# A change to a kernel

A Trainium2 kernel in raw Bass. Each change is traced through the code before it is run; then its result is given, and at the end why.

## The inputs

The reference program's inputs, by name, type and shape:

~~~text
x: float32 [4, 512, 512]
ctx_512: float32 [4, 512, 128]
L0_xattn_Wq: float32 [128, 128]
L0_xattn_Wk: float32 [128, 128]
L0_xattn_gamma_raw: float32 []
L0_ffn_w_gate: float32 [2048, 512]
L0_ffn_w_up: float32 [2048, 512]
L0_ffn_w_down: float32 [512, 2048]
L1_ffn_weight: bfloat16 [512, 512]
~~~

## The kernel

This version passes the check below. Parts that the changes do not touch are left out, as marked.

~~~python
from contextlib import ExitStack
import numpy as np
import concourse.bass as bass
import concourse.mybir as mybir
from concourse.alu_op_type import AluOpType as ALU
ACT = mybir.ActivationFunctionType
AX = mybir.AxisListType
F32, F16, BF16, I32 = mybir.dt.float32, mybir.dt.float16, mybir.dt.bfloat16, mybir.dt.int32
P = 128
B, S, D = 4, 512, 512
C = 128
I = 2048
NT = B * S // P
TB = S // P
KT = D // P
IT = I // P
KV, HD = 8, 16
G = 4
HEADS = KV * G
TOPK = int(S * 0.3)
TARGET = TOPK - 4.0
COUNTS = 4
MORE = 5
SHARED = NT // 2
EPS = 1e-5
R32 = 1.5 * 2.0 ** 23
QB = 128.0
SIM_SCALE = 1.0 / (np.sqrt(32.0) * 4)
PAIRS = ((0, 0), (0, 1), (1, 0), (0, 2), (2, 0), (1, 1))
KROWS = HD * len(PAIRS)
ROWS = KROWS + 3
AHEAD = 2048 + 1024 + 128
VW = 32
def words(shape, dtype):
    n = 1
    for s in shape:
        n *= s
    return n * mybir.dt.size(dtype) // 4
class Arena:
    def __init__(self, tensor, start=0):
        self.tensor, self.at = tensor, start
    def take(self, shape, dtype=F32, parts=P):
        n = words(shape, dtype)
        piece = self.tensor[0:parts, self.at:self.at + n]
        self.at += n
        if dtype != F32:
            piece = piece.bitcast(dtype)
        names = "abcd"[:len(shape)]
        if len(shape) > 1:
            piece = piece.rearrange(f"p ({' '.join(names)}) -> p {' '.join(names)}",
                                    **{n: s for n, s in zip(names, shape)})
        return piece
def program(nc, x, ctx_in, wq, wk, gamma, w_gate, w_up, w_down, w_out, eye, had, out):
    with ExitStack() as stack:
        total = 53200
        mem = stack.enter_context(nc.sbuf_tensor("mem", [P, total], F32))
        ps = stack.enter_context(nc.psum_tensor("ps", [P, 8, 512], F32))
        a = Arena(mem)
        m = dict(
            X=a.take([NT, D]),
            CTX=a.take([NT, C]),
            EYE=a.take([P]), HAD=a.take([P]), ONES=a.take([P]),
            EYEB=a.take([P], BF16),
            WGT=a.take([KT, I], BF16), WUT=a.take([KT, I], BF16), WDT=a.take([IT, D], BF16),
            WOT=a.take([KT, D], BF16),
            GAM=a.take([4]),
            WM=a.take([4]),
            XM=a.take([NT]), XQS=a.take([NT]), GS=a.take([NT]), US=a.take([NT]),
            NHALF=a.take([NT]),
            KP=a.take([3, NT * P], BF16),
            AMAX=a.take([NT]),
# ... lines 72 to 74 left out
        m["QD"] = nc.dram_tensor("q_parts", (3, D, NT * P), BF16).ap()
        m["KD"] = nc.dram_tensor("k_parts", (3, C, NT * P), BF16).ap()
# ... lines 77 to 82 left out
        m["ld"] = [stack.enter_context(nc.semaphore(f"stacks_loaded_{n}")) for n in range(4)]
# ... lines 84 to 87 left out
def round_e4m3(v, y, t, mg, o):
    v.tensor_scalar(t.bitcast(I32), y.bitcast(I32), 0x7F800000, None, ALU.bitwise_and)
    v.drain()
    v.tensor_scalar(mg, t, 2.0 ** -6, 1.5 * 2.0 ** 20, ALU.max, ALU.mult)
    v.drain()
    v.tensor_tensor(t, y, mg, ALU.add)
    v.drain()
    return v.tensor_tensor(o, t, mg, ALU.subtract)
def prepare(nc, stack, mem, base, ps, m, x, ctx_in, wq, wk, gamma, w_gate, w_up, w_down, w_out, eye, had):
    sem = lambda n: stack.enter_context(nc.semaphore(n))
    a = Arena(mem, base)
    raw = [a.take([IT * D]) for _ in range(3)]
    WO = Arena(mem, base + 3 * IT * D).take([KT, D], BF16)
    a = Arena(mem, base)
    SIM = a.take([NT, S])
    qk = Arena(mem, a.at)
    CT, QT, KTT = qk.take([NT * P]), qk.take([NT * P]), qk.take([NT * P])
    TH = a.take([NT, S])
    WQ, WK, WQT, WKT = a.take([P]), a.take([P]), a.take([P]), a.take([P])
    at = a.at
    CMP = a.take([NT, S], BF16)
    XH = Arena(mem, at).take([2, TB, S])
    SGN = a.take([S])
    KR = a.take([2, S])
# ... lines 112 to 116 left out
    BEST, PICK, IOTA = (a.take([NT, 9]) for _ in range(3))
    assert a.at <= base + 3 * IT * D
    a = Arena(mem, base + 3 * IT * D + words([KT, D], BF16))
    PART = a.take([3, 4])
    WSUM = a.take([4])
    WS = a.take([4])
    AM = a.take([2])
    st = a.take([NT, 6])
    mv = a.take([NT, 2])
    var, rstd, t0, t1 = (a.take([NT]) for _ in range(4))
    assert a.at <= mem.shape[1]
    small, late, wo_ld = sem("constants_loaded"), sem("ctx_loaded"), sem("fp8_weight_loaded")
# ... lines 129 to 135 left out
    var_ok, rs_ok, kp_ok, gam_ok, aff_ok = (sem(n) for n in ("variance_ready", "rstd_ready", "k_parts_ready", "gamma_tanh",
                                                             "scale_shift_ready"))
    def stats(v, X):
        for i in range(NT):
            v.bn_stats(st[:, i, :], X[:, i, :])
        v.drain()
        for i in range(NT):
            v.bn_aggr(mv[:, i, :], st[:, i, :])
        v.drain()
    with nc.Block() as block:
        @block.sync
        def _(sp):
# ... lines 148 to 159 left out
            for b in range(B):
                sp.dma_start(m["CTX"][:, b * TB:(b + 1) * TB, :],
                             ctx_in[b].rearrange("(t p) d -> p t d", p=P)).then_inc(late, 16)
            sp.wait_ge(late, 16 * B)
        terns = (m["WDT"].rearrange("p t o -> p (t o)"), raw[0].bitcast(BF16)[:, 0:I * D // P],
                 raw[1].bitcast(BF16)[:, 0:I * D // P])
        dests = (m["WGT"], m["WUT"], m["WDT"])
        NG = I * D // P // P // 8
        def dest(n, g):
            if n < 2:
                return dests[n][:, g // 2, (g % 2) * 1024:(g % 2) * 1024 + 1024]
            return dests[n].rearrange("p t o -> p (t o)")[:, g * 1024:(g + 1) * 1024]
        def shared(k):
            return k >= 2 * NG and k % 2 == 1
        def evacuated(eng, k):
            if shared(k):
                eng.wait_ge(ev_a, sum(shared(j) for j in range(k + 1)))
            else:
                eng.wait_ge(ev_v, sum(not shared(j) for j in range(k + 1)))
# ... lines 179 to 198 left out
        def _(pool):
            pool.memset(m["ONES"], 1.0).then_inc(small, 1)
            pool.memset(m["NHALF"], -0.5).then_inc(small, 1)
            pool.wait_ge(small, 48 + 2)
            pool.wait_ge(var_ok, 1)
            pool.tensor_tensor(rstd, var, m["NHALF"], ALU.pow).then_inc(rs_ok, 1)
            pool.wait_ge(wo_max, 1)
            pool.partition_all_reduce(AM[:, 1:2], AM[:, 0:1], P, bass.bass_isa.ReduceOp.max).then_inc(pool_max, 1)
            pool.wait_ge(aff_ok, 1)
            for i in range(NT):
                pool.tensor_scalar(m["X"][:, i, :], m["X"][:, i, :], t0[:, i:i + 1], t1[:, i:i + 1], ALU.mult, ALU.add)
        @block.tensor
        def _(pe):
            pe.wait_ge(small, 48 + 2)
            def total(n):
                pe.wait_ge(act_sum, n + 1)
                pe.matmul(ps[:, n, 0:4], m["ONES"], PART[:, n, :], start=True, stop=True).then_inc(sum_ps, 1)
            total(0)
            pe.wait_ge(wo_ok, 1)
# ... lines 218 to 222 left out
            for n in range(3):
# ... lines 224 to 226 left out
                T = terns[n]
# ... lines 228 to 242 left out
        def _(v):
# ... lines 244 to 252 left out
            v.drain()
            v.tensor_scalar(var, mv[:, :, 1], EPS, None, ALU.add).then_inc(var_ok, 1)
            v.wait_ge(wo_ld, 16)
            v.tensor_reduce(AM[:, 0:1], WO, AX.XY, ALU.max, apply_absolute_value=True).then_inc(wo_max, 1)
            v.wait_ge(gam_ok, 1)
            g = m["GAM"]
            v.tensor_scalar(g[:, 2:3], g[:, 1:2], 0.125, 0.125, ALU.mult, ALU.add)
            v.tensor_scalar(g[:, 3:4], g[:, 1:2], -0.5, 0.5, ALU.mult, ALU.add)
            v.drain()
            v.wait_ge(rs_ok, 1)
            v.tensor_scalar(t1, rstd, g[:, 3:4], None, ALU.mult)
            v.drain()
# ... lines 265 to 278 left out
            for n in range(3):
# ... lines 280 to 294 left out
                v.drain()
                v.tensor_scalar(terns[n], terns[n], 1.0, None, ALU.min).then_inc(tern, 1)
                for k in range(n * NG, (n + 1) * NG):
                    if not shared(k):
# ... lines 299 to 308 left out
    with nc.Block() as block:
        @block.sync
        def _(sp):
            sp.dma_start(WQ, wq).then_inc(gl, 16)
            sp.dma_start(WK, wk).then_inc(gl, 16)
            sp.wait_ge(gl, 32)
            sp.wait_ge(kp_ok, 1)
            sp.dma_start(m["KD"].rearrange("q c s -> c q s"), m["KP"]).then_inc(gl, 16)
            sp.wait_ge(gl, 48)
        @block.tensor
        def _(pe):
# ... lines 320 to 327 left out
            def heads(b):
                pe.wait_ge(cts, b + 1)
                if b >= 2:
                    pe.wait_ge(qks, 2 * (b - 1))
                for n, w in enumerate((WQT, WKT)):
                    pe.matmul(ps[:, 2 * (b % 2) + n, :], w, CT[:, b * S:(b + 1) * S], start=True, stop=True).then_inc(qkps, 1)
            heads(0)
            heads(1)
            for b in range(B):
                pe.wait_ge(qks, 2 * (b + 1))
                pe.wait_ge(cts, B)
                for i in range(b * TB, (b + 1) * TB):
                    if i >= 4:
                        pe.wait_ge(sim_ok, i - 3)
                    pe.matmul(ps[:, 4 + i % 4, :], QT[:, i * P:(i + 1) * P], KTT[:, b * S:(b + 1) * S],
                              start=True, stop=True).then_inc(sim_ps, 1)
                if b + 2 < B:
                    heads(b + 2)
# ... lines 346 to 360 left out
            def heads(b):
                act.wait_ge(qkps, 2 * b + 1)
                act.activation(QT[:, b * S:(b + 1) * S], ps[:, 2 * (b % 2), :], ACT.Copy, scale=float(SIM_SCALE)).then_inc(qks, 1)
                act.wait_ge(qkps, 2 * b + 2)
                act.activation(KTT[:, b * S:(b + 1) * S], ps[:, 2 * (b % 2) + 1, :], ACT.Copy).then_inc(qks, 1)
# ... lines 366 to 389 left out
        def _(pool):
            for b in range(B):
# ... lines 392 to 398 left out
                pool.drain()
                pool.tensor_tensor(m["KP"][:, 2, sl], KR[:, 0, :], m["KP"][:, 1, sl], ALU.subtract)
                ins = pool.drain()
            ins.then_inc(kp_ok, 1)
            for j in range(9):
                pool.memset(IOTA[:, :, j], float(j)).then_inc(iota_ok, 1)
            pool.wait_ge(var_ok, 2)
            pool.tensor_tensor(rstd, var, m["NHALF"], ALU.pow).then_inc(rs_ok, 1)
            pool.wait_ge(bad_ok, 1)
            pool.partition_all_reduce(bad[:, 1:2], bad[:, 0:1], P, bass.bass_isa.ReduceOp.max).then_inc(bad_ok, 1)
            pool.wait_ge(bad_ok, 3)
            pool.partition_all_reduce(bad[:, 3:4], bad[:, 2:3], P, bass.bass_isa.ReduceOp.max).then_inc(bad_ok, 1)
            for i in range(NT):
                pool.wait_ge(th, i + 1)
                pool.tensor_scalar(TH[:, i, :], TH[:, i, :], m["GAM"][:, 2:3], m["GAM"][:, 2:3],
                                   ALU.mult, ALU.add).then_inc(thf, 1)
            pool.wait_ge(var_ok, 3)
            pool.tensor_tensor(rstd, var, m["NHALF"], ALU.pow).then_inc(rs_ok, 1)
        def radix_select(v):
            ib, ic, icb, iK, iF = (q.bitcast(I32) for q in (best, cand, cbits, keep, f0))
# ... lines 419 to 421 left out
            with v.Fori(0, 32):
                v.drain()
                v.tensor_scalar(ic, ib, ibit[:, 0:1], None, ALU.bitwise_or)
                v.drain()
                v.tensor_scalar(iF, ic, -1, 31, ALU.bitwise_xor, ALU.arith_shift_right)
                v.drain()
                v.tensor_scalar(iF, iF, -2 ** 31, None, ALU.bitwise_or)
                v.drain()
                v.tensor_tensor(icb, ic, iF, ALU.bitwise_xor)
# ... lines 431 to 436 left out
                v.drain()
                v.tensor_scalar(iK, iK, ibit[:, 0:1], None, ALU.bitwise_and)
                v.drain()
                v.tensor_tensor(ib, ib, iK, ALU.bitwise_or)
                v.tensor_scalar(ibit, ibit, 1, None, ALU.logical_shift_right)
            v.drain()
            v.tensor_scalar(iF, ib, -1, 31, ALU.bitwise_xor, ALU.arith_shift_right)
            v.drain()
            v.tensor_scalar(iF, iF, -2 ** 31, None, ALU.bitwise_or)
            v.drain()
            v.tensor_tensor(icb, ib, iF, ALU.bitwise_xor)
            v.drain()
        @block.vector
        def _(v):
# ... lines 451 to 454 left out
            for i in range(NT):
                v.wait_ge(sim_ok, i + 1)
                v.bn_stats(st[:, i, :], SIM[:, i, :])
            v.drain()
            for i in range(NT):
                v.bn_aggr(mv[:, i, :], st[:, i, :])
            v.drain()
            v.tensor_scalar(var, mv[:, :, 1], 1e-30, None, ALU.add).then_inc(var_ok, 1)
            v.wait_ge(rs_ok, 2)
            v.tensor_tensor(dev, var, rstd, ALU.mult)
            v.drain()
            v.scalar_tensor_tensor(out=thr, in0=dev, scalar=0.528, in1=mv[:, :, 0], op0=ALU.mult, op1=ALU.add)
            v.tensor_scalar(dt, dev, -1.0, None, ALU.mult)
            v.memset(cold, TARGET)
            v.tensor_scalar(slo, dev, 1.0 / 600, None, ALU.mult)
            v.tensor_scalar(shi, dev, 1.0 / 40, None, ALU.mult)
            v.drain()
            def count(k, own):
# ... lines 473 to 476 left out
                if own < NT:
                    v.wait_ge(sg_ok, k + 1)
                    v.tensor_scalar(cnt[:, own:NT], signs[:, own:NT], 0.5, S / 2.0, ALU.mult, ALU.add)
                    v.drain()
                v.tensor_scalar(off, cnt, -TARGET, None, ALU.add)
                if k:
                    v.tensor_tensor(dc, cnt, cold, ALU.subtract)
                v.drain()
                v.tensor_tensor(off2, off, off, ALU.mult)
            def advance(k):
                if k:
                    v.tensor_tensor(slope, dt, dc, ALU.mult)
                    v.tensor_tensor(dc2, dc, dc, ALU.mult)
                    v.drain()
                    v.tensor_scalar(dc2, dc2, 1.0, None, ALU.max)
                    v.drain()
                    v.reciprocal(dc2, dc2)
                    v.drain()
                    v.tensor_tensor(slope, slope, dc2, ALU.mult)
                    v.drain()
                    v.tensor_tensor(slope, slope, slo, ALU.max)
                    v.drain()
                    v.tensor_tensor(slope, slope, shi, ALU.min)
                else:
                    v.tensor_scalar(slope, dev, 1.0 / 190, None, ALU.mult)
                v.drain()
                v.tensor_tensor(slope, slope, off, ALU.mult)
# ... lines 504 to 507 left out
                v.tensor_tensor(thr, thr, dt, ALU.add)
                v.tensor_scalar(dt, dt, -1.0, None, ALU.mult)
                v.drain()
            for k in range(COUNTS):
                if k < COUNTS - 1:
                    v.tensor_scalar(nthr, thr, -1.0, None, ALU.mult).then_inc(thr_ok, 1)
                    count(k, SHARED)
                    advance(k)
# ... lines 516 to 518 left out
            limit = int(np.float32(20.0).view(np.int32))
            v.tensor_reduce(bad[:, 0:1], off2, AX.X, ALU.max).then_inc(bad_ok, 1)
            v.wait_ge(bad_ok, 2)
            with v.If(v.value_load(bad[0:1, 1:2].bitcast(I32)) > limit):
# ... lines 523 to 527 left out
            v.drain()
            v.tensor_reduce(bad[:, 2:3], off2, AX.X, ALU.max).then_inc(bad_ok, 1)
            v.tensor_copy(BEST[:, :, 0], thr)
            v.tensor_scalar(rank, off, -1.0, TOPK - TARGET, ALU.mult, ALU.add)
            for i in range(NT):
                v.scalar_tensor_tensor(out=KR[:, i % 2, :], in0=CMP[:, i, :], scalar=-3e38, in1=SIM[:, i, :],
                                       op0=ALU.mult, op1=ALU.add)
                v.drain()
                v.max(BEST[:, i, 1:9], KR[:, i % 2, :])
            v.drain()
            v.wait_ge(iota_ok, 9)
# ... lines 539 to 541 left out
            v.drain()
            v.tensor_reduce(cbits, PICK, AX.X, ALU.add)
            v.drain()
            v.wait_ge(bad_ok, 4)
            with v.If(v.value_load(bad[0:1, 3:4].bitcast(I32)) > limit):
                radix_select(v)
            def masked(b):
                for i in range(b * TB, (b + 1) * TB):
                    v.wait_ge(thf, i + 1)
                    v.scalar_tensor_tensor(out=SIM[:, i, :], in0=SIM[:, i, :], scalar=cbits[:, i:i + 1],
                                           in1=TH[:, i, :], op0=ALU.is_ge, op1=ALU.mult).then_inc(ab, 1)
            def add(b):
                for i in range(b * TB, (b + 1) * TB):
                    v.wait_ge(atp, i + 1)
                    v.tensor_tensor(m["X"][:, i, :], m["X"][:, i, :], ps[:, i % 4, :], ALU.add).then_inc(xup, 1)
                v.drain()
                for i in range(b * TB, (b + 1) * TB):
                    v.bn_stats(st[:, i, :], m["X"][:, i, :])
                v.drain()
                for i in range(b * TB, (b + 1) * TB):
                    v.bn_aggr(mv[:, i, :], st[:, i, :])
                v.drain()
                v.tensor_scalar(nmean[:, b * TB:(b + 1) * TB], mv[:, b * TB:(b + 1) * TB, 0], -1.0, None, ALU.mult).then_inc(nm_ok, 1)
                if b == B - 1:
                    v.tensor_scalar(var, mv[:, :, 1], EPS, None, ALU.add).then_inc(var_ok, 1)
            def deviation(b):
                v.wait_ge(xh_ok, TB * (b + 1))
                v.tensor_reduce(mxp[:, b * TB:(b + 1) * TB], XH[:, b % 2, :, :], AX.X, ALU.max).then_inc(xr_ok, 1)
            masked(0)
            masked(1)
# ... lines 572 to 581 left out
            v.drain()
            v.wait_ge(rs_ok, 3)
            v.tensor_tensor(t0, mxp, rstd, ALU.mult)
            v.drain()
            v.tensor_scalar(t0, t0, EPS, None, ALU.max)
            v.drain()
            v.reciprocal(t1, t0)
# ... lines 589 to 592 left out
            v.drain()
            v.tensor_copy(m["XM"], mv[:, :, 0])
            v.drain()
def after(i, n):
    return not isinstance(i, int) or i >= n
def column(t, i):
    return t[:, i:i + 1] if isinstance(i, int) else t[:, bass.ds(i, 1)]
def tile(t, i):
    return t[:, i, :] if isinstance(i, int) else t[:, bass.ds(i, 1), :].rearrange("p a d -> p (a d)")
NLD = 16 * 2 * len(PAIRS)
def load_stacks(sp, m, d, b):
    for j, (qp, kp) in enumerate(PAIRS):
        rows = slice(HD * j, HD * (j + 1))
        for src, dst, w in ((m["QD"][qp], m["QS"], 2 * G * HD), (m["KD"][kp], m["KS"], 2 * HD)):
            sp.dma_start(dst[rows, d, :, :], src[w * d:w * (d + 1), bass.ds(b * S, S)]
                         .rearrange("(h r) s -> r h s", r=HD)).then_inc(m["ld"][d], 16)
def ffn(nc, stack, mem, base, ps, m):
    sem = lambda n: stack.enter_context(nc.semaphore(n))
    a = Arena(mem, base)
    XS = a.take([2, D])
    XQ = a.take([D])
    GC = a.take([2])
    QP = a.take([2, 3, KT, 2 * P], BF16)
    XQT = a.take([2, KT, P], BF16)
    SG = a.take([2, 512])
    H0, H1 = a.take([2, IT, P]), a.take([IT, P])
    ZT = a.take([2, 4, P])
    YC, HQ = a.take([4, 512]), a.take([4, 512])
    HQT = a.take([IT, P], BF16)
    ZEROS = a.take([KT, P])
    XN, XNT, XR = a.take([D]), a.take([KT, P]), a.take([KT, P])
    st, mv = a.take([6]), a.take([2])
    var, rstd, t0, t1 = (a.take([1]) for _ in range(4))
    YM = a.take([4])
    YS, C2 = a.take([1]), a.take([2])
    assert a.at <= mem.shape[1] - AHEAD, a.at
    Gp, Up, Y, Dn, TA, TBk, TC = ps[:, 0, :], ps[:, 1, :], ps[:, 2:4, :], ps[:, 4, :], ps[:, 5, :], ps[:, 6, :], ps[:, 7, :]
    names = ("x_quantised", "x_transposed_ps", "x_transposed", "gate_in_psum", "up_in_psum", "silu_ready", "inner_ready",
             "sums_by_vector", "sums_by_pool", "sums_transposed_ps", "sums_transposed", "hadamard_in_psum", "hadamard_in_sbuf",
             "inner_scale", "inner_quantised", "inner_transposed_ps", "inner_transposed", "down_in_psum", "x_updated",
             "variance", "rstd", "normal_ready", "normal_transposed_ps", "part0_ready", "parts_ready",
             "scaled_x")
    (xq_ok, xt_ps, xt_ok, g_ps, u_ps, sg_ok, in_ok, hv_ok, hp_ok, zt_ps, zt_ok, y_ps, yc_ok,
     ys_ok, hq_ok, ht_ps, ht_ok, d_ps, x_ok, var_ok, rs_ok, n_ok, n_ps, q0_ok, q_ok, xs_ok) = (sem(n) for n in names)
    qd_ok = [sem(f"parts_stored_{n}") for n in range(2)]
    FS = 56
    def steps(eng, step):
        for i in range(TB):
            step(i, i, 0, [i >= lag for lag in range(5)])
        with eng.Fori(1, B) as b:
            for t in range(TB):
                step(b * TB + t, t, b, [True] * 5)
        for i in range(NT, NT + 4):
            step(i, i % TB, B, [i - lag < NT for lag in range(5)])
    with nc.Block() as block:
        @block.sync
        def _(sp):
            for h in range(NT // 2):
                sp.wait_ge(q_ok, 2 * (h + 1))
                for q in range(3):
                    sp.dma_start(m["QD"][q, :, h * 2 * P:(h + 1) * 2 * P].rearrange("(d p) s -> p d s", p=P),
                                 QP[:, h % 2, q, :, :]).then_inc(qd_ok[h % 2], 16)
                if h == NT // 2 - 3:
                    sp.wait_ge(u_ps, 4 * NT)
                    for n in range(2):
                        sp.wait_ge(qd_ok[n], 48 * (NT // 4 - 1))
                    for d in range(4):
                        load_stacks(sp, m, d, 0)
            for n in range(2):
                sp.wait_ge(qd_ok[n], 48 * NT // 4)
        @block.scalar
        def _(act):
            def step(i, t, b, has):
                def quantise(c):
                    if c == 0:
                        act.wait_ge(ys_ok, i - 2)
                        if after(i, 4):
                            act.wait_ge(ht_ps, 4 * (i - 3))
                    act.activation(HQ[:, c, :], YC[:, c, :], ACT.Copy, bias=R32, scale=YS[:, 0:1]).then_inc(hq_ok, 1)
                if has[0]:
                    if after(i, 1):
                        act.wait_ge(xt_ps, i)
                    act.wait_ge(xs_ok, i + 1)
                    act.activation(XQ, XS[:, t % 2, :], ACT.Copy, bias=R32).then_inc(xq_ok, 1)
                if has[3]:
                    quantise(0)
                for c in range(4):
                    if has[2]:
                        act.wait_ge(zt_ps, 4 * (i - 2) + c + 1)
                        if after(i, 3) or c >= 2:
                            act.wait_ge(y_ps, 4 * (i - 2) + c - 1)
                        act.activation(ZT[:, c % 2, :, :], TBk.rearrange("p (a b) -> p a b", a=4), ACT.Copy).then_inc(zt_ok, 1)
                    if has[0]:
                        act.wait_ge(g_ps, 4 * i + c + 1)
                        if after(i, 1) or c >= 2:
                            act.wait_ge(in_ok, 4 * i + c - 1)
                        act.activation(SG[:, c % 2, :], Gp, ACT.Silu, scale=GC[:, t % 2:t % 2 + 1]).then_inc(sg_ok, 1)
                    if has[3] and c < 3:
                        quantise(c + 1)
                    if has[2]:
                        act.wait_ge(y_ps, 4 * (i - 2) + c + 1)
                        if c == 0 and has[3]:
                            act.wait_ge(hq_ok, 4 * (i - 3) + 1)
                        act.activation(YC[:, c, :], Y[:, c % 2, :], ACT.Copy).then_inc(yc_ok, 1)
                    if has[4] and c == 1:
                        if after(i, 5):
                            act.wait_ge(q_ok, i - 4)
                        act.wait_ge(n_ps, i - 3)
                        act.activation(XNT, TC.rearrange("p (a b) -> p a b", a=KT), ACT.Copy).then_inc(q0_ok, 1)
            steps(act, step)
        @block.tensor
        def _(pe):
            def step(i, t, b, has):
                if has[4]:
                    pe.wait_ge(ht_ok, 4 * (i - 3))
                    if after(i, 5):
                        pe.wait_ge(x_ok, i - 4)
                    for q in range(IT):
                        ins = pe.matmul(Dn, HQT[:, q, :], m["WDT"][:, q, :], start=q == 0, stop=q == IT - 1)
# ... lines 712 to 719 left out
                for c in range(4):
# ... lines 721 to 749 left out
                    if has[2]:
# ... lines 751 to 753 left out
                        for q in range(4):
                            ins = pe.matmul(Y[:, c % 2, q * P:(q + 1) * P], ZT[:, c % 2, q, :], m["HAD"], start=True, stop=True)
                        ins.then_inc(y_ps, 1)
                    if has[4] and c == 1:
                        pe.wait_ge(n_ok, i - 3)
                        if has[0]:
                            pe.wait_ge(xt_ok, i + 1)
                        elif after(i, 5):
                            pe.wait_ge(q0_ok, i - 4)
                        for k in range(KT):
# ... lines 764 to 766 left out
        def level(eng, lev, slot, lo, hi):
            h = 8 >> lev
            bufs = (H0[:, slot, :, lo:hi], H1[:, :, lo:hi])
            s4, d4 = (x.rearrange("p (n two h) f -> p n two h f", two=2, h=h) for x in (bufs[lev % 2], bufs[1 - lev % 2]))
            eng.tensor_tensor(d4[:, :, 0], s4[:, :, 0], s4[:, :, 1], ALU.add)
            eng.tensor_tensor(d4[:, :, 1], s4[:, :, 0], s4[:, :, 1], ALU.subtract)
            return eng.drain()
        @block.gpsimd
        def _(pool):
# ... lines 776 to 779 left out
            def step(i, t, b, has):
                if has[1]:
                    pool.wait_ge(in_ok, 4 * i)
                    level(pool, 0, (t - 1) % 2, FS, P)
                if has[4]:
                    pool.wait_ge(var_ok, i - 3)
                    pool.tensor_tensor(rstd, var, m["NHALF"][:, 0:1], ALU.pow).then_inc(rs_ok, 1)
                if has[1]:
                    for lev in (1, 2, 3):
                        ins = level(pool, lev, (t - 1) % 2, FS, P)
                    ins.then_inc(hp_ok, 1)
                if has[4]:
                    slot, cols = t // 2, slice(t % 2 * P, (t % 2 + 1) * P)
                    part = [QP[:, slot, q, :, cols] for q in range(3)]
                    if after(i, 8) and t % 2 == 0:
                        pool.wait_ge(qd_ok[slot], 48 * (b - 1))
                    pool.wait_ge(q0_ok, i - 3)
                    pool.tensor_tensor(part[0], XNT, ZEROS, ALU.add)
                    pool.drain()
                    pool.tensor_tensor(XR, XNT, part[0], ALU.subtract)
                    pool.drain()
                    pool.tensor_scalar(part[1], XR, 1.0, 0.0, ALU.mult, ALU.add)
                    pool.drain()
                    pool.tensor_tensor(part[2], XR, part[1], ALU.subtract)
                    pool.drain().then_inc(q_ok, 1)
            steps(pool, step)
        @block.vector
        def _(v):
            def step(i, t, b, has):
                if has[0]:
                    if after(i, 2):
                        v.wait_ge(sg_ok, 4 * (i - 1))
                    v.tensor_scalar(XS[:, t % 2, :], tile(m["X"], i), column(m["XM"], i), column(m["XQS"], i),
                                    ALU.subtract, ALU.mult)
                    v.tensor_copy(GC[:, t % 2:t % 2 + 1], column(m["GS"], i))
                    v.drain().then_inc(xs_ok, 1)
                if has[1]:
                    v.drain()
                    level(v, 0, (t - 1) % 2, 0, FS)
                if has[0]:
                    v.wait_ge(xt_ps, i + 1)
# ... lines 821 to 824 left out
                if has[4]:
                    X = tile(m["X"], i - 4)
                    v.wait_ge(d_ps, i - 3)
                    v.scalar_tensor_tensor(out=X, in0=Dn, scalar=C2[:, t % 2:t % 2 + 1], in1=X, op0=ALU.mult, op1=ALU.add).then_inc(x_ok, 1)
                    v.drain()
                    v.bn_stats(st, X)
                    v.drain()
                    v.bn_aggr(mv, st)
                    v.drain()
                    if after(i, 5):
                        v.wait_ge(rs_ok, i - 4)
                    v.tensor_scalar(var, mv[:, 1:2], EPS, None, ALU.add).then_inc(var_ok, 1)
                for c in range(4):
                    if has[1] and c:
                        ins = level(v, c, (t - 1) % 2, 0, FS)
                        if c == 3:
                            ins.then_inc(hv_ok, 1)
                    if has[0]:
# ... lines 843 to 846 left out
                        v.tensor_tensor(H0[:, t % 2, 4 * c:4 * c + 4, :], SG[:, c % 2, :].rearrange("p (a b) -> p a b", a=4),
                                        Up.rearrange("p (a b) -> p a b", a=4), ALU.mult).then_inc(in_ok, 1)
                    if has[4] and c == 0:
                        v.wait_ge(rs_ok, i - 3)
                        if after(i, 5):
                            v.wait_ge(n_ps, i - 4)
                        v.tensor_scalar(XN, X, mv[:, 0:1], rstd[:, 0:1], ALU.subtract, ALU.mult).then_inc(n_ok, 1)
                    if has[3]:
                        v.wait_ge(ht_ps, 4 * (i - 3) + c + 1)
                        if c == 0 and has[4]:
                            v.wait_ge(d_ps, i - 3)
                        v.tensor_scalar(HQT[:, 4 * c:4 * c + 4, :], TA.rearrange("p (a b) -> p a b", a=4),
                                        -R32, QB - 1, ALU.add, ALU.min).then_inc(ht_ok, 1)
                    if has[2]:
                        v.wait_ge(yc_ok, 4 * (i - 2) + c + 1)
                        v.tensor_reduce(YM[:, c:c + 1], YC[:, c, :], AX.X, ALU.max, apply_absolute_value=True)
                if has[2]:
                    v.drain()
                    v.tensor_reduce(t0, YM, AX.X, ALU.max)
                    v.drain()
                    v.tensor_scalar(t0, t0, column(m["US"], i - 2), EPS, ALU.mult, ALU.max)
                    v.drain()
                    v.reciprocal(t1, t0)
                    v.tensor_scalar(C2[:, t % 2:t % 2 + 1], t0, m["WM"][:, 2:3], 1.0 / QB, ALU.mult, ALU.mult)
                    v.drain()
                    if has[3]:
                        v.wait_ge(hq_ok, 4 * (i - 2))
                    v.tensor_scalar(YS, t1, column(m["US"], i - 2), QB, ALU.mult, ALU.mult).then_inc(ys_ok, 1)
            steps(v, step)
def attention(nc, stack, mem, base, ps, m):
    sem = lambda n: stack.enter_context(nc.semaphore(n))
    a = Arena(mem, base)
    PT = a.take([2 * TB, G, S])
    OT = a.take([S])
    MX = a.take([2, G, TB])
    MN = a.take([2, P], parts=TB * G)
    NM = a.take([2, 3, P], BF16, parts=TB * G)
    NR = a.take([P], parts=TB * G)
    RC = a.take([TB, G])
    AV = a.take([TB, G, HD])
    XC = a.take([TB, S])
    st, mv = a.take([TB, 6]), a.take([TB, 2])
    var = a.take([TB])
    assert a.at <= mem.shape[1] - AHEAD, a.at
    QS, KS, V, ZR, ld = m["QS"], m["KS"], m["V"], m["ZR"], m["ld"]
    SM = (ps[:, 0:2, :], ps[:, 2:4, :])
    ST = ps[:, 4:7, :]
    OUT = ps[:, 7, :]
    BANKS = ((0, 1, 2) * 5 + (1,))
    sh_ok = [sem(f"shift_loaded_{n}") for n in range(2)]
    names = ("row_scores_ps", "maxima_ready", "maxima_transposed_ps",
             "maxima_transposed", "shift_parts", "scores_in_psum", "exp_ready", "values_used", "out_in_sbuf",
             "out_transposed_ps", "quotient_ready", "x_updated_t", "value_slot", "variance4", "rstd4")
    (sm_ps, mx_ok, mt_ps, mt_ok, s_ok, st_ps, e_ok, pv_ok, o_ok, ot_ps, av_ok,
     x_ok, v_ok, var_ok, rs_ok) = (sem(n) for n in names)
    def fourth(g, b, head):
        if head:
            return [g - 4] if g >= 4 and after(b, 1) else []
        return range(TB) if g == 2 else []
    def use(g, c):
        return (g + (c + 1 if c else 0)) % 2
    NG = B * KV
    def steps(eng, step):
        for u in range(KV):
            step(u, u, 0, True, u >= 1, u >= 2, u >= 3)
        with eng.Fori(1, B) as b:
            for g in range(KV):
                step(b * KV + g, g, b, True, True, True, True)
        for u in range(NG, NG + 3):
            step(u, u % KV, B, False, u - 1 < NG, u - 2 < NG, True)
    with nc.Block() as block:
        @block.sync
        def _(sp):
            def step(u, g, b, head, shift, main, quot):
                if head and g % 2 == 0 and after(b, 1):
                    sp.wait_ge(st_ps, 32 * (b * 4 + g // 2 - 3))
                    load_stacks(sp, m, g // 2, b)
            steps(sp, step)
        @block.gpsimd
        def _(pool):
            def step(u, g, b, head, shift, main, quot):
                if head and g % 2 == 0:
                    d = g // 2
                    if after(u, 8):
                        pool.wait_ge(pv_ok, 4 * (u - 6))
                    pool.tensor_copy(V[:, d, :, :, 0:HD], m["CTX"][:, bass.ds(b * TB, TB), 2 * HD * d:2 * HD * (d + 1)]
                                     .rearrange("p t (k r) -> p t k r", k=2)).then_inc(v_ok, 1)
                if shift:
                    k = (g - 1) % 2
                    pool.wait_ge(mt_ok, u)
                    if after(u, 3):
                        pool.wait_ge(sh_ok[k], 48 * (4 * b + (g - 3) // 2 + 1))
                    pool.tensor_tensor(NM[:, k, 0, :], MN[:, k, :], ZR, ALU.add)
                    pool.drain()
                    pool.tensor_tensor(NR, MN[:, k, :], NM[:, k, 0, :], ALU.subtract)
                    pool.drain()
                    pool.tensor_tensor(NM[:, k, 1, :], NR, ZR, ALU.add)
                    pool.drain()
                    pool.tensor_tensor(NM[:, k, 2, :], NR, NM[:, k, 1, :], ALU.subtract).then_inc(s_ok, 1)
                    w, bb = (g - 1) % KV, b if g else b - 1
                    if k == 0:
                        pool.wait_ge(ld[w // 2], NLD * (bb + 1))
                    pool.wait_ge(s_ok, u)
                    pool.tensor_tensor(ZR[:, 0:1], ZR[:, 0:1], ZR[:, 0:1], ALU.add)
                    pool.drain()
                    for q in range(3):
                        pool.dma_start(QS[KROWS + q:KROWS + q + 1, w // 2, G * k:G * k + G, :], NM[:, k, q, :]).then_inc(sh_ok[k], 16)
                if quot:
                    pool.wait_ge(av_ok, u - 2)
                    kv = (g - 3) % KV
                    bb = b if g >= 3 else b - 1
                    X = m["X"][:, bass.ds(bb * TB, TB), kv * G * HD:(kv + 1) * G * HD]
                    pool.tensor_tensor(X, X, AV.rearrange("p t j r -> p t (j r)"), ALU.add).then_inc(x_ok, 1)
                if TB - 1 in fourth(g, b, head):
                    pool.wait_ge(var_ok, b)
                    pool.tensor_tensor(m["RSTD4"][:, bass.ds((b - 1) * TB, TB)], var, m["NHALF"][:, 0:TB], ALU.pow).then_inc(rs_ok, 1)
            steps(pool, step)
        @block.tensor
        def _(pe):
            def scores(u, g, b, n):
                d, k, t, j = (g - 2) % KV // 2, g % 2, n // G, n % G
                if n == 0:
                    pe.wait_ge(sh_ok[k], 48 * (4 * b + (g - 2) // 2 + 1))
                last = n - 1
                while BANKS[last % 16] != BANKS[n]:
                    last -= 1
                if last >= 0 or after(u, 3):
                    pe.wait_ge(e_ok, 16 * (u - 2) + last + 1)
                pe.matmul(ST[:, BANKS[n], :], KS[0:ROWS, d, k, t * P:(t + 1) * P],
                          QS[0:ROWS, d, G * k + j, :], start=True, stop=True).then_inc(st_ps, 1)
            def rows(u, g, b, c):
                d, k, t = g // 2, g % 2, c // 2
                if c == 0 and k == 0:
                    pe.wait_ge(ld[d], NLD * (b + 1))
                if c == 2:
                    if after(u, 1):
                        pe.wait_ge(mt_ok, u)
                elif after(u, 1) or c >= 1:
                    pe.wait_ge(mx_ok, 8 * u + (-1, 1, None, 2, 3, 4, 5, 6)[c])
                for h in range(2):
                    ins = pe.matmul(SM[use(g, c)][:, h, :], QS[0:KROWS, d, G * k + 2 * (c % 2) + h, t * P:(t + 1) * P],
                                    KS[0:KROWS, d, k, :], start=True, stop=True)
                ins.then_inc(sm_ps, 1)
            def values(w, g, b, t):
                if t == 0:
                    if g % 2 == 0:
                        pe.wait_ge(v_ok, 4 * b + g // 2 + 1)
                    if after(w, 1):
                        pe.wait_ge(av_ok, w)
                pe.wait_ge(e_ok, 16 * w + 4 * t + 4)
                for j in range(G):
                    ins = pe.matmul(OUT[VW * j:VW * (j + 1), :], V[:, g // 2, t, g % 2, :], PT[:, g % 2 * TB + t, j, :],
                                    start=t == 0, stop=t == TB - 1, skip_group_check=True)
                ins.then_inc(pv_ok, 1)
            def step(u, g, b, head, shift, main, quot):
                late = lambda t: values(u - 3, (g - 3) % KV, b if g >= 3 else b - 1, t)
                for t in range(TB):
                    for j in range(G):
                        if main:
                            scores(u, g, b, G * t + j)
                        if head and j % 2 == 0:
                            rows(u, g, b, 2 * t + j // 2)
                        if shift and t == 0 and j == 1:
                            pe.wait_ge(mx_ok, 8 * u)
                            pe.transpose(SM[use(g, 0) ^ 1][0:TB * G, 0, 0:P], MX[:, (g - 1) % 2, :, :].rearrange("p j t -> p (j t)"),
                                         m["EYE"]).then_inc(mt_ps, 1)
                        if quot and (t, j) in ((0, 1), (0, 3), (1, 1)):
                            late({(0, 1): 1, (0, 3): 2, (1, 1): 3}[t, j])
                    if quot and t == 2:
                        pe.wait_ge(o_ok, u - 2)
                        for q in range(TB):
                            ins = pe.transpose(OUT[:, q * P:(q + 1) * P], OT[:, q * P:(q + 1) * P], m["EYE"])
                        ins.then_inc(ot_ps, 1)
                if main:
                    values(u - 2, (g - 2) % KV, b if g >= 2 else b - 1, 0)
            steps(pe, step)
        @block.scalar
        def _(act):
            def step(u, g, b, head, shift, main, quot):
                if main:
                    if after(u, 4):
                        act.wait_ge(pv_ok, 4 * (u - 3))
                    for n in range(16):
                        act.wait_ge(st_ps, 16 * (u - 2) + n + 1)
                        act.activation(PT[:, g % 2 * TB + n // G, n % G, :], ST[:, BANKS[n], :], ACT.Exp, scale=HD ** -0.5).then_inc(e_ok, 1)
                        if n == 7 and quot:
                            sums_out(u)
                elif quot:
                    sums_out(u)
            def sums_out(u):
                act.wait_ge(pv_ok, 4 * (u - 2))
                if after(u, 4):
                    act.wait_ge(ot_ps, u - 3)
                act.activation(OT, OUT, ACT.Copy).then_inc(o_ok, 1)
            steps(act, step)
        @block.vector
        def _(v):
            def step(u, g, b, head, shift, main, quot):
                for c in range(8):
                    if head:
                        v.wait_ge(sm_ps, 8 * u + c + 1)
                        if c == 0 and after(u, 2):
                            v.wait_ge(mt_ps, u - 1)
                        v.tensor_reduce(MX[:, g % 2, 2 * (c % 2):2 * (c % 2) + 2, c // 2:c // 2 + 1], SM[use(g, c)], AX.X, ALU.max,
                                        negate=True).then_inc(mx_ok, 1)
                    if shift and c == 0:
                        v.wait_ge(mt_ps, u)
                        if after(u, 3):
                            v.wait_ge(s_ok, u - 2)
                        v.tensor_copy(MN[:, (g - 1) % 2, :], SM[use(g, 0) ^ 1][0:TB * G, 0, 0:P]).then_inc(mt_ok, 1)
                    if quot and c == 5:
                        v.wait_ge(ot_ps, u - 2)
                        T = OUT.rearrange("p (t j c) -> p t j c", t=TB, j=G)
                        v.reciprocal(RC, T[:, :, :, HD:HD + 1].rearrange("p t j c -> p t (j c)"))
                        v.drain()
                        if after(u, 4):
                            v.wait_ge(x_ok, u - 3)
                        v.tensor_tensor(AV, T[:, :, :, 0:HD], RC[:, :, :, None].to_broadcast([P, TB, G, HD]), ALU.mult).then_inc(av_ok, 1)
                for t in fourth(g, b, head):
                    normal(b, t)
            def normal(b, t):
                v.wait_ge(x_ok, KV * b)
                v.bn_stats(st[:, t, :], tile(m["X"], (b - 1) * TB + t))
                v.drain()
                v.bn_aggr(mv[:, t, :], st[:, t, :])
                v.drain()
                v.tensor_scalar(XC[:, t, :], tile(m["X"], (b - 1) * TB + t), mv[:, t, 0:1], None, ALU.subtract)
                if t == TB - 1:
                    v.tensor_copy(m["MEAN4"][:, bass.ds((b - 1) * TB, TB)], mv[:, :, 0])
                    v.tensor_scalar(var, mv[:, :, 1], EPS, None, ALU.add).then_inc(var_ok, 1)
                    v.drain()
                    v.tensor_reduce(m["AMAX"][:, bass.ds((b - 1) * TB, TB)], XC, AX.X, ALU.max, apply_absolute_value=True)
                    v.drain()
                    v.wait_ge(rs_ok, b)
            steps(v, step)
def fp8_product(nc, stack, mem, base, ps, m, out):
    sem = lambda n: stack.enter_context(nc.semaphore(n))
    a = Arena(mem, base)
    YV, T, MG = (a.take([4, D]) for _ in range(3))
    YQ = a.take([4, D], BF16)
    YT = a.take([2, KT, P], BF16)
    OB = a.take([2, D], BF16)
    AM, SC, BI, t0 = (a.take([NT]) for _ in range(4))
    A1, A2, SX, IX, SO = (a.take([1]) for _ in range(5))
    names = ("row_amax", "amax_of_all", "scales_ready", "scaled", "rounded", "rounded_transposed_ps", "rounded_transposed",
             "product_ps", "product_bf16", "result_ready", "stored")
    (am_ok, ax_ok, sc_ok, y_ok, r_ok, yt_ps, yt_ok, o_ps, o_ok, f_ok, stored) = (sem(n) for n in names)
    with nc.Block() as block:
        @block.gpsimd
        def _(pool):
            pool.wait_ge(am_ok, 1)
            pool.partition_all_reduce(A2, A1, P, bass.bass_isa.ReduceOp.max).then_inc(ax_ok, 1)
            for i in range(NT):
                pool.wait_ge(o_ok, i + 1)
                pool.tensor_tensor(m["X"][:, i, :], m["X"][:, i, :], OB[:, i % 2, :], ALU.add).then_inc(f_ok, 1)
        @block.vector
        def _(v):
            v.tensor_tensor(AM, m["AMAX"], m["RSTD4"], ALU.mult)
            v.drain()
            v.tensor_reduce(A1, AM, AX.X, ALU.max).then_inc(am_ok, 1)
            v.wait_ge(ax_ok, 1)
            v.tensor_scalar(SX, A2, 1.0 / 448.0, 1e-12, ALU.mult, ALU.max)
            v.drain()
            v.reciprocal(IX, SX)
            v.tensor_scalar(SO, SX, m["WM"][:, 3:4], None, ALU.mult)
            v.drain()
            v.tensor_scalar(SC, m["RSTD4"], IX, None, ALU.mult)
            v.drain()
            v.scalar_tensor_tensor(out=BI, in0=m["MEAN4"], scalar=-1.0, in1=SC, op0=ALU.mult, op1=ALU.mult).then_inc(sc_ok, 1)
            for i in range(0, NT, 2):
                v.wait_ge(y_ok, i + 2)
                if i >= 4:
                    v.wait_ge(yt_ps, i - 2)
# ... lines 1120 to 1124 left out
            def tail(i):
                act.wait_ge(yt_ps, i + 1)
                if i >= 2:
                    act.wait_ge(o_ps, i - 1)
                act.activation(YT[:, i % 2, :, :], ps[:, i % 2, :].bitcast(BF16)[:, 0:D].rearrange("p (k s) -> p k s", k=KT),
                               ACT.Copy).then_inc(yt_ok, 1)
            def product(i):
                act.wait_ge(o_ps, i + 1)
                if i >= 2:
                    act.wait_ge(f_ok, i - 1)
                act.activation(OB[:, i % 2, :], ps[:, 2 + i % 2, :], ACT.Copy, scale=SO[:, 0:1]).then_inc(o_ok, 1)
# ... lines 1136 to 1147 left out
            def transposes(i):
                pe.wait_ge(r_ok, i // 2 + 1)
                if i >= 2:
                    pe.wait_ge(yt_ok, i - 1)
                for k in range(KT):
                    ins = pe.transpose(ps[:, i % 2, :].bitcast(BF16)[:, k * P:(k + 1) * P], YQ[:, i % 4, k * P:(k + 1) * P], m["EYEB"])
                ins.then_inc(yt_ps, 1)
# ... lines 1155 to 1165 left out
        def _(sp):
            for i in range(NT):
                sp.wait_ge(f_ok, i + 1)
                sp.dma_start(out[i // TB, (i % TB) * P:(i % TB + 1) * P, :], m["X"][:, i, :]).then_inc(stored, 16)
            sp.wait_ge(stored, 16 * NT)
_INS = ["x", "ctx_512", "L0_xattn_Wq", "L0_xattn_Wk", "L0_xattn_gamma_raw", "L0_ffn_w_gate", "L0_ffn_w_up",
        "L0_ffn_w_down", "L1_ffn_weight"]
def hadamard(n):
    h = np.ones((1, 1), np.float32)
    while h.shape[0] < n:
        h = np.block([[h, h], [h, -h]])
    return h.astype(np.float32)
def kernel(**inputs):
# ... lines 1179 to 1185 left out
    args = [nc.dram_tensor(f"in_{n}", a.shape, mybir.dt.from_np(a.dtype), kind="ExternalInput").ap() for n, a in given.items()]
    out = nc.dram_tensor("out", (B, S, D), F32, kind="ExternalOutput").ap()
# ... lines 1188 to 1191 left out
~~~

## The check

Each version is built for the chip and then run in the instruction-level simulator with its race detector on. The run must end, and the outputs must be finite and agree with the reference within bounds. A version can fail by a data race, a semaphore race, a deadlock, NaN or inf, wrong values, a read of memory that it has not written, or a refusal by the build. The simulator fills memory that was never written with NaN and refuses most reads of bytes that still belong to an earlier tile. The race detector takes semaphore waits and drains, with what follows from them, as order. Queue order serves between TensorE's matmuls and transposes, except in the row-tile case below; on another engine it does not order a compute instruction's write after an earlier compute instruction's read, whatever the distance. It also counts as data races, when nothing orders them, two engines on one PSUM bank and 32-partition quadrant, reads included; two matmuls from different row tiles of one tiling mode into one bank and quadrant; and two Pool instructions in which different Q7 cores both read or both write the same 16 partitions, the cores being counted from each operand's start partition. A wait on an engine's compute instruction covers its earlier compute instructions. Most reads of SBUF or PSUM bytes last written under another tensor's name are refused, padding included.

## Change 1, to the kernel above

~~~diff
--- before.py
+++ after.py
@@ -635,7 +635,7 @@
     (xq_ok, xt_ps, xt_ok, g_ps, u_ps, sg_ok, in_ok, hv_ok, hp_ok, zt_ps, zt_ok, y_ps, yc_ok,
      ys_ok, hq_ok, ht_ps, ht_ok, d_ps, x_ok, var_ok, rs_ok, n_ok, n_ps, q0_ok, q_ok, xs_ok) = (sem(n) for n in names)
     qd_ok = [sem(f"parts_stored_{n}") for n in range(2)]
-    FS = 56
+    FS = 40
     def steps(eng, step):
         for i in range(TB):
             step(i, i, 0, [i >= lag for lag in range(5)])
@@ -884,7 +884,7 @@
     NR = a.take([P], parts=TB * G)
     RC = a.take([TB, G])
     AV = a.take([TB, G, HD])
-    XC = a.take([TB, S])
+    XC = a.take([S])
     st, mv = a.take([TB, 6]), a.take([TB, 2])
     var = a.take([TB])
     assert a.at <= mem.shape[1] - AHEAD, a.at
@@ -1010,8 +1010,8 @@
                             pe.wait_ge(mx_ok, 8 * u)
                             pe.transpose(SM[use(g, 0) ^ 1][0:TB * G, 0, 0:P], MX[:, (g - 1) % 2, :, :].rearrange("p j t -> p (j t)"),
                                          m["EYE"]).then_inc(mt_ps, 1)
-                        if quot and (t, j) in ((0, 1), (0, 3), (1, 1)):
-                            late({(0, 1): 1, (0, 3): 2, (1, 1): 3}[t, j])
+                        if quot and (t, j) in ((0, 1), (0, 3), (1, 3)):
+                            late({(0, 1): 1, (0, 3): 2, (1, 3): 3}[t, j])
                     if quot and t == 2:
                         pe.wait_ge(o_ok, u - 2)
                         for q in range(TB):
@@ -1029,7 +1029,7 @@
                     for n in range(16):
                         act.wait_ge(st_ps, 16 * (u - 2) + n + 1)
                         act.activation(PT[:, g % 2 * TB + n // G, n % G, :], ST[:, BANKS[n], :], ACT.Exp, scale=HD ** -0.5).then_inc(e_ok, 1)
-                        if n == 7 and quot:
+                        if n == 8 and quot:
                             sums_out(u)
                 elif quot:
                     sums_out(u)
@@ -1062,22 +1062,32 @@
                         if after(u, 4):
                             v.wait_ge(x_ok, u - 3)
                         v.tensor_tensor(AV, T[:, :, :, 0:HD], RC[:, :, :, None].to_broadcast([P, TB, G, HD]), ALU.mult).then_inc(av_ok, 1)
-                for t in fourth(g, b, head):
-                    normal(b, t)
-            def normal(b, t):
-                v.wait_ge(x_ok, KV * b)
-                v.bn_stats(st[:, t, :], tile(m["X"], (b - 1) * TB + t))
-                v.drain()
-                v.bn_aggr(mv[:, t, :], st[:, t, :])
-                v.drain()
-                v.tensor_scalar(XC[:, t, :], tile(m["X"], (b - 1) * TB + t), mv[:, t, 0:1], None, ALU.subtract)
-                if t == TB - 1:
-                    v.tensor_copy(m["MEAN4"][:, bass.ds((b - 1) * TB, TB)], mv[:, :, 0])
-                    v.tensor_scalar(var, mv[:, :, 1], EPS, None, ALU.add).then_inc(var_ok, 1)
-                    v.drain()
-                    v.tensor_reduce(m["AMAX"][:, bass.ds((b - 1) * TB, TB)], XC, AX.X, ALU.max, apply_absolute_value=True)
-                    v.drain()
+                    for t in fourth(g, b, head):
+                        if head:
+                            normal(b, t, c - 1)
+                        elif c == 7:
+                            for part in range(4):
+                                normal(b, t, part)
+                if TB - 1 in fourth(g, b, head):
                     v.wait_ge(rs_ok, b)
+            def normal(b, t, part):
+                X = tile(m["X"], (b - 1) * TB + t)
+                if part == 0:
+                    v.wait_ge(x_ok, KV * b)
+                    v.bn_stats(st[:, t, :], X)
+                    v.drain()
+                if part == 1:
+                    v.bn_aggr(mv[:, t, :], st[:, t, :])
+                    v.drain()
+                    if t == TB - 1:
+                        v.tensor_copy(m["MEAN4"][:, bass.ds((b - 1) * TB, TB)], mv[:, :, 0])
+                        v.tensor_scalar(var, mv[:, :, 1], EPS, None, ALU.add).then_inc(var_ok, 1)
+                if part == 2:
+                    v.tensor_scalar(XC, X, mv[:, t, 0:1], None, ALU.subtract)
+                    v.drain()
+                if part == 3:
+                    v.tensor_reduce(column(m["AMAX"], (b - 1) * TB + t), XC, AX.X, ALU.max, apply_absolute_value=True)
+                    v.drain()
             steps(v, step)
 def fp8_product(nc, stack, mem, base, ps, m, out):
     sem = lambda n: stack.enter_context(nc.semaphore(n))
~~~

### Trace

1. The diff, hunk by hunk.
- `FS = 56` becomes `FS = 40` in `ffn`: the column border between `level(v, ..., 0, FS)` and `level(pool, ..., FS, P)`, over `H0` and `H1`.
- `XC` shrinks from `[TB, S]` to `[S]`; `st`, `mv` and `var` move down by 1536 words.
- PE in `attention`: `late(3)` moves from (t, j) = (1, 1) to (1, 3); it touches `OUT` (bank 7), `pv_ok`, `e_ok`.
- ACT: `sums_out(u)` runs after n == 8 instead of n == 7; `OUT`, `OT`, `o_ok`.
- Vector: `normal` is cut into parts 0 to 3 and moved into the `for c in range(8)` loop; `wait_ge(rs_ok, b)` goes to the end of the step; `AMAX` is written one column per tile.

2. `FS`. Vector covers columns 0 to 39 and Pool 40 to 127 in every level. `level` slices `lo:hi` on the last dimension only, and the rearrange acts on the 16-entry dimension, so 40 and 88 columns are both legal. The halves stay disjoint in `H0` and `H1` for all four levels. Pool operands still start at partition 0, so each Q7 core keeps its own partitions. `hv_ok` and `hp_ok` still fire after level 3 of each side. Some PE and vector lines of the `ffn` steps are left out; every printed use of the border goes through `FS`. The arithmetic per element is unchanged. Closed.

3. Space and shape of `XC`. The arena shrinks, so its assert is safer. `a.take([S])` gives [P, 512]; `tile(...)` gives [P, 512] for a Python int and for a loop value through its rearrange; `tensor_reduce` over X then gives one element per partition, and `column(m["AMAX"], ...)` is [P, 1]. `column` takes the `bass.ds` branch inside `Fori`, the same kind of index as `tile` takes. All are SBUF fp32 operands of Vector, starting at partition 0.

4. Does moving `late(3)` and `sums_out` close a cycle? Take step u with main and quot. PE issues scores 0 to 7, with rows 0 to 3 between, then `late(3)`, then scores 8 to 11 with rows 4 and 5, and then waits `o_ok, u - 2`.
- `late(3)` waits `e_ok` at 16(u-3) + 16 = 16(u-2): the exponentials of the preceding step. Met without this step.
- Scores 6 and 7 are on banks 0 and 1, last used by n = 3 and n = 4; ACT does both before `sums_out`.
- ACT's n = 8 needs `st_ps` 16(u-2) + 9, from score 8, issued right after `late(3)`. Then `sums_out` waits `pv_ok` 4(u-2), which is the increment of `late(3)`: w = u-3, t = 3 gives 4(u-3) + 4.
- Scores 9, 10 and 11 need exponentials 6, 7 and 8. The last one is the close call: bank 2 was last used by n = 8, and the wait is 16(u-2) + 9. In ACT's code the exponential of n = 8, with its `then_inc(e_ok, 1)`, stands before `if n == 8 and quot`, so ACT passes it before it can block. No cycle.

5. Are `OUT` and `PT` still ordered? In step u, `late(1)`, `late(2)` and `late(3)` write bank 7; ACT reads it after `pv_ok` 4(u-2); PE transposes into it after `o_ok`; Vector reads after `ot_ps, u - 2`; the `values(u - 2, ..., 0)` at the step's end waits `av_ok` u-2. `late(3)` stays between the first values and the ACT read, so one engine at a time holds the bank. For `PT`, `late(3)` reads the slot of head u-3, while ACT in step u writes the slot of head u-2, the other parity. ACT's next step waits `pv_ok` 4(u-2), which covers `late(3)`. At u = 34 main is False: PE still issues all three `late` calls and ACT takes `elif quot`.

6. `normal` by hand in the loop. At b = 1, g = 4 (u = 12), `fourth` gives [0]. The calls carry part = c - 1: c = 0 gives -1 and emits no instruction, c = 1 to 4 give parts 0 to 3, c = 5 to 7 give 4 to 6 and emit none. Steps g = 5, 6, 7 take tiles 1, 2, 3. So all four parts run once per tile.

7. Can the earlier `v.wait_ge(x_ok, KV * b)` block? It now stands at c = 1 of step 12 and needs 8. Pool raises `x_ok` to u-2 in step u, hence to 8 in step 10, after `av_ok` 8, which Vector raised in step 10 at c = 5. Pool's shift work of step 10 waits `mt_ok` 10, also raised by then, and on loads whose `st_ps` condition lies in earlier heads. Nothing there needs Vector's step 12. PE's rows wait only on `mx_ok`; those reduces follow once Vector passes. For the tail, u = 34, g = 2, head False: the calls run at c == 7, after the quotient at c == 5 raised `av_ok` to 32, so Pool can reach `x_ok` 32. Had they run at c < 5 they would have blocked; `elif c == 7` closes that.

8. `var_ok` and `rs_ok`. At g = 7, part 1 (c = 2) raises `var_ok` to b. Pool's step 8b+7 first does its quotient, needing `av_ok` 8b+5 from Vector's c = 5 of this step, then `wait_ge(var_ok, b)`, then raises `rs_ok`. Vector waits `rs_ok, b` only after the whole c loop, so it has already given `av_ok`. A wait placed inside part 1 would have stalled; it is outside. The next write of `var` comes after that wait, so Pool's read is ordered before it. Values run 1, 2, 3 in the loop and 4 in the tail, with one incrementer each.

9. Single `XC`: can one tile's subtract overwrite data still being read? Part 2 writes `XC` and drains; part 3 reads it and drains; the next tile's part 2 follows. In the tail the four tiles run back to back with the same drains. The Trainium skill's VectorE page warns that the per-op pipeline flush does not make a same-engine read-after-write safe; here explicit `v.drain()` calls stand between each producer and consumer: `bn_stats` to `bn_aggr`, `bn_aggr` to `MEAN4`, `var` and the subtract, subtract to reduce.

10. Removed lines. The old code drained after `var` and then reduced all four `XC` rows; the new reduce needs only its own row, and every `AMAX` column gets written: tile (b-1)*4 + t for b = 1 to 3 in the loop and b = 4 in the tail, 16 columns. `MEAN4` reads all four `mv` rows at t = 3, each drained earlier. The reduce of `SM` into `MX` needs none of the old drains, because steps g < 4 have none and rely on `mt_ps`. `RC` is rewritten only after `ot_ps`, whose chain passes through `values(..., 0)` waiting on the previous `av_ok`.

11. X tiles: Vector reads tiles of batch b-1 after `x_ok` 8b, while Pool at g >= 4 writes batch b tiles. These are disjoint, and the wait covers Pool's earlier additions. Maximum values per row are the same as before.

12. Weighing: no fault was met. The riskiest new point is ACT blocking after n = 8 while PE needs exponential 8 for score 11; the increment of `e_ok` before `sums_out` closes it. Next is the reused `XC`, closed by the drain in part 3. The forecast is a pass, with some doubt left for the unprinted `ffn` lines.

Verdict before the run: it passes the check (chance of passing: 93 in 100).

### Result

The version passed the check.

## Why change 1 passed

A near version deadlocked:

~~~text
DeadlockException: Deadlock detected!
simulate(): machine quiescent with 10 timeline(s) still parked — deadlock:
  Core 0: DVE waits for PL, PL waits for DVE.
  The program has branches, so an instruction said to be still to come may never run.
  Core 0: DVE is stuck at I-8375 (RegisterAlu, just before kernel.py:1050): rstd4 (Sem205) is 0 and must be >= 1. PL I-4983 (TensorTensor, kernel.py:962) would add 1, but comes 3 instructions after I-9035, where PL is stuck; 1 more instruction would add to it.
[cut]
~~~

From that version to this one:

~~~diff
--- before.py
+++ after.py
@@ -636,5 +636,5 @@
      ys_ok, hq_ok, ht_ps, ht_ok, d_ps, x_ok, var_ok, rs_ok, n_ok, n_ps, q0_ok, q_ok, xs_ok) = (sem(n) for n in names)
     qd_ok = [sem(f"parts_stored_{n}") for n in range(2)]
-    FS = 56
+    FS = 40
     def steps(eng, step):
         for i in range(TB):
@@ -1011,6 +1011,6 @@
                             pe.transpose(SM[use(g, 0) ^ 1][0:TB * G, 0, 0:P], MX[:, (g - 1) % 2, :, :].rearrange("p j t -> p (j t)"),
                                          m["EYE"]).then_inc(mt_ps, 1)
-                        if quot and (t, j) in ((0, 1), (1, 1), (1, 3)):
-                            late({(0, 1): 1, (1, 1): 2, (1, 3): 3}[t, j])
+                        if quot and (t, j) in ((0, 1), (0, 3), (1, 3)):
+                            late({(0, 1): 1, (0, 3): 2, (1, 3): 3}[t, j])
                     if quot and t == 2:
                         pe.wait_ge(o_ok, u - 2)
@@ -1069,4 +1069,6 @@
                             for part in range(4):
                                 normal(b, t, part)
+                if TB - 1 in fourth(g, b, head):
+                    v.wait_ge(rs_ok, b)
             def normal(b, t, part):
                 X = tile(m["X"], (b - 1) * TB + t)
@@ -1087,6 +1089,4 @@
                     v.tensor_reduce(column(m["AMAX"], (b - 1) * TB + t), XC, AX.X, ALU.max, apply_absolute_value=True)
                     v.drain()
-                    if t == TB - 1:
-                        v.wait_ge(rs_ok, b)
             steps(v, step)
 def fp8_product(nc, stack, mem, base, ps, m, out):
~~~

The easiest place to break is the Vector–Pool exchange at g = 7. In step 8b+7, Pool first runs its quotient, `pool.wait_ge(av_ok, u - 2)`. Only then does it wait on `var_ok` and run the `ALU.pow` that raises `rs_ok`. Vector raises that `av_ok` under `if quot and c == 5`. Since `normal(b, t, c - 1)` runs part 3 at c = 4, a wait on `rs_ok` there stands before c = 5.

The near version had `if t == TB - 1: v.wait_ge(rs_ok, b)` at the end of part 3. Its message shows DVE needing `rstd4` ≥ 1 at 0 (so b = 1, u = 15), and PL stuck at I-9035, 3 instructions before the TensorTensor I-4983 that would add 1. The message does not name PL's semaphore; likely it is `av_ok`, which must reach 13.

This version puts the wait after the whole c loop, under `if TB - 1 in fourth(g, b, head)`, so `av_ok` is already given. The wait still stands before `var` is next written, so Pool's read stays ordered. In the tail the parts run at c == 7, after the quotient. The deciding rule, that each queue waits in its program order, follows from the code and the message.

The other moved waits hold: exponential 8 increments `e_ok` before `sums_out`, and `late(3)` precedes score 8.

On a chip. No chip run of this version is shown, and a pass in the simulator leaves that open.

The trace in hindsight. The forecast was right. Step 8 decided it: `av_ok` 8b+5 is raised at c = 5, and the wait on `rs_ok` follows the c loop. It saw that an earlier wait would stall, as the near version's did.

Step 7 is false twice. "on loads whose `st_ps` condition lies in earlier heads": in step 10, g = 2 gives k = 1, so the wait on `ld` under `if k == 0` is skipped; Pool waits on `sh_ok[1]` for 192 and on `s_ok` for 10. "PE's rows wait only on `mx_ok`": they also wait on `ld[d]` at c = 0 with k = 0, and on `mt_ok` at c = 2. Neither changes the verdict.

Step 12's doubt about unprinted `ffn` lines with `FS = 40` is settled by the pass, for the simulator only.

To carry over. When work that ends in a wait on another engine is moved into a loop, check whether that engine must first get a signal that the same loop gives in a later trip; here the wait on `rs_ok` had to stay behind the `av_ok` of c = 5.
